# A change to a kernel

A Trainium2 kernel in Tile for eight cores. Each change is traced through the code before it is run; then its result is given, and at the end why.

## The inputs

From the reference program:

~~~python
kernel_name = 'mk_perceiver_d1_seqx_r8_78c792'
~~~

The reference program's inputs, by name, type and shape, before any split over the cores:

~~~text
x: bfloat16 [16, 64, 512]
ctx_4096: bfloat16 [16, 128, 512]
L0_xattn_Wq: bfloat16 [4096, 512]
L0_xattn_Wk: bfloat16 [1024, 512]
L0_xattn_Wv: bfloat16 [1024, 512]
L0_xattn_Wd: bfloat16 [512, 4096]
L0_attn_Wq: bfloat16 [512, 512]
L0_attn_bq: bfloat16 [512]
L0_attn_Wk: bfloat16 [512, 512]
L0_attn_bk: bfloat16 [512]
L0_attn_Wv: bfloat16 [512, 512]
L0_attn_bv: bfloat16 [512]
L0_attn_Wo: bfloat16 [512, 512]
L0_attn_bo: bfloat16 [512]
L0_ffn_W_base: bfloat16 [512, 512]
L0_ffn_b_base: bfloat16 [512]
L0_ffn_W_gate: bfloat16 [8, 512]
L0_ffn_W_thr: bfloat16 [1, 512]
L0_ffn_b_thr: bfloat16 [1]
L0_ffn_A: bfloat16 [8, 16, 512]
L0_ffn_B: bfloat16 [8, 512, 16]
~~~

## The kernel

This version passes the check below.

~~~python
import contextlib
import ml_dtypes
import numpy as np
import concourse.bass as bass
from concourse import mybir
from concourse.kernels.custom_comms.operand import DstId, remote_transfer
from concourse.libnrt import PhysicalAddress, get_dma_mask_from_physical, logical_to_physical_core_id
BF = mybir.dt.bfloat16
F32 = mybir.dt.float32
AF = mybir.ActivationFunctionType
OP = mybir.AluOpType
AX = mybir.AxisListType.X
GROUPS = [list(range(8))]
NEG = -1.0e30
HG = ("core_b", "hbm")
def input_shard_spec():
    return {
        "x": ("core_a", None, None),
        "ctx_4096": ("core_a", None, None),
        "L0_xattn_Wq": (HG, None),
        "L0_xattn_Wk": (HG, None),
        "L0_xattn_Wv": (HG, None),
        "L0_xattn_Wd": (None, HG),
    }
def _consts():
    p = np.arange(128)
    inv = 1.0 / 10000.0 ** (np.arange(0, 128, 2, dtype=np.float32) / 128.0)
    ang = np.arange(64, dtype=np.float32)[:, None] * inv[None, :]
    cos = np.concatenate([np.cos(ang), np.cos(ang)], 1).T
    sin = np.concatenate([np.sin(ang), np.sin(ang)], 1).T
    key = np.arange(64)
    mask = np.where(key[None, :] <= (p % 64)[:, None], 0.0, NEG)
    big = np.concatenate([cos, sin, mask], 1).astype(ml_dtypes.bfloat16)
    pm = np.stack([(p % 32 < 16), (p % 32 >= 16)], 1).astype(np.float32)
    return big, pm
def _phys(arm, rank):
    return logical_to_physical_core_id(arm.logical - arm.logical % 8 + rank, arm.node_id_4, trn_type="TRN2")
def _writes(arm, ranks, per_write):
    me, taken, out = _phys(arm, arm.logical % 8), 0, []
    for r in ranks:
        dst = _phys(arm, r)
        free = get_dma_mask_from_physical(me, dst) & ~taken
        mine = [e for e in range(16) if free >> e & 1][:per_write]
        assert len(mine) == per_write
        mask = sum(1 << e for e in mine)
        taken |= mask
        out.append((r, PhysicalAddress.from_phys(dst), mask))
    return out
def kernel(tc, ins, outs):
    nc = tc.nc
    out = outs[0]
    big_np, pm_np = _consts()
    big_d = nc.inline_tensor(big_np, name="c_big")
    pm_d = nc.inline_tensor(pm_np, name="c_pm")
    ctx, x = ins["ctx_4096"], ins["x"]
    xf = x[:, :, :].flatten_outer_dims()
    outf = out[:, :, :].flatten_outer_dims()
    scale1 = 128.0 ** -0.5
    scale2 = 0.25
    pid = nc.sync.partition_id()
    with tc.sbuf_pool(name="w", bufs=1) as sp, tc.sbuf_pool(name="wk", bufs=2) as wk:
        def T(shape, dt, name):
            return sp.tile(shape, dt, name=name)
        def W(shape, dt, name):
            return wk.tile(shape, dt, name=name)
        ident = T([128, 128], BF, "ident")
        cx = T([128, 4, 512], BF, "cx")
        xs = T([128, 4, 512], BF, "xs")
        wkT = T([128, 4, 256], BF, "wkT")
        wvT = T([128, 4, 256], BF, "wvT")
        wqT = T([128, 4, 1024], BF, "wqT")
        wdT = T([128, 8, 512], BF, "wdT")
        big = T([128, 192], BF, "big")
        pm = T([128, 2], F32, "pm")
        xo = T([128, 512], BF, "xo")
        xr = xf.rearrange("(t p) d -> p t d", p=128)
        nc.gpsimd.memset(ident[:], 1.0)
        nc.gpsimd.affine_select(out=ident[:], in_=ident[:], pattern=[[-1, 128]], compare_op=OP.is_equal, fill=0.0, base=0, channel_multiplier=1)
        for t in range(4):
            (nc.scalar if t % 2 else nc.sync).dma_start(out=cx[:, t, :], in_=ctx[2 * t:2 * t + 2, 0:64, :])
        nc.sync.dma_start(out=xs[:, 0:2, :], in_=xr[:, 0:2, :])
        nc.sync.dma_start_transpose(out=wkT[:], in_=ins["L0_xattn_Wk"][:, :])
        nc.sync.dma_start(out=xs[:, 2:4, :], in_=xr[:, 2:4, :])
        mhalf = T([128, 1], F32, "mhalf")
        vbd = T([128, 2, 16, 34], BF, "vbd")
        nc.gpsimd.memset(vbd[:], 0.0)
        nc.sync.dma_start_transpose(out=wvT[:], in_=ins["L0_xattn_Wv"][:, :])
        nc.sync.dma_start(out=big[:], in_=big_d[:, :])
        nc.sync.dma_start_transpose(out=wqT[:, :, 0:512], in_=ins["L0_xattn_Wq"][0:512, :])
        nc.sync.dma_start_transpose(out=wqT[:, :, 512:1024], in_=ins["L0_xattn_Wq"][512:1024, :])
        for i in range(2):
            nc.sync.dma_start_transpose(out=wdT[:, 4 * i:4 * i + 4, :], in_=ins["L0_xattn_Wd"][:, 512 * i:512 * i + 512])
        wT = {}
        for nm in ("L0_attn_Wo", "L0_attn_Wq", "L0_attn_Wk", "L0_attn_Wv", "L0_ffn_W_base"):
            wT[nm] = T([128, 4, 512], BF, "T" + nm)
            nc.sync.dma_start_transpose(out=wT[nm][:], in_=ins[nm][:, :])
        gt = T([16, 512], BF, "gt")
        nc.gpsimd.memset(gt[:], 0.0)
        nc.sync.dma_start(out=gt[0:8, :], in_=ins["L0_ffn_W_gate"][:, :])
        nc.sync.dma_start(out=gt[8:9, :], in_=ins["L0_ffn_W_thr"][:, :])
        wgx = T([128, 4, 144], BF, "wgx")
        nc.sync.dma_start_transpose(out=wgx[:, :, 0:128], in_=ins["L0_ffn_A"][:, :, :].rearrange("e r d -> (e r) d"))
        nc.sync.dma_start_transpose(out=wgx[:, :, 128:144], in_=gt[:])
        bnat = T([128, 8, 4, 16], BF, "bnat")
        nc.sync.dma_start(out=bnat[:], in_=ins["L0_ffn_B"][:, :, :].rearrange("e (p j) r -> p e j r", j=4))
        brow = T([1, 5, 512], BF, "brow")
        for i, nm in enumerate(("L0_attn_bq", "L0_attn_bk", "L0_attn_bo", "L0_ffn_b_base", "L0_attn_bv")):
            nc.sync.dma_start(out=brow[:, i, :], in_=ins[nm][:].unsqueeze(0))
        grow = T([1, 144], BF, "grow")
        nc.gpsimd.memset(grow[:], 0.0)
        nc.sync.dma_start(out=grow[:, 136:137], in_=ins["L0_ffn_b_thr"][:].unsqueeze(0))
        ones = T([1, 128], BF, "ones")
        nc.gpsimd.memset(ones[:], 1.0)
        nc.sync.dma_start(out=pm[:], in_=pm_d[:, :])
        nc.sync.dma_start(out=xo[:], in_=xf[bass.ds((pid % 4) * 128, 128), :])
        cosT, sinT, mask64 = big[:, 0:64], big[:, 64:128], big[:, 128:192]
        maskb = mask64.unsqueeze(1).to_broadcast([128, 8, 64])
        nc.gpsimd.memset(mhalf[:], -0.5)
        nc.gpsimd.memset(vbd[0:64, :, :, 32:33], 1.0)
        nc.gpsimd.memset(vbd[64:128, :, :, 33:34], 1.0)
        def rstd_of(mv, n, tag):
            ve = W([128, n], F32, "ve" + tag)
            nc.vector.tensor_scalar(out=ve[:], in0=mv[:, :, 1], scalar1=1e-5, scalar2=None, op0=OP.add)
            rs = W([128, n], F32, "rs" + tag)
            nc.gpsimd.tensor_tensor(out=rs[:], in0=ve[:], in1=mhalf[:].to_broadcast([128, n]), op=OP.pow)
            return rs
        def rope_mul(dst, src, tab, eng=None):
            (eng or nc.vector).tensor_tensor(out=dst, in0=src, in1=tab.unsqueeze(1).to_broadcast([128, 8, 64]), op=OP.mult)
        every = [T([128, 8, 256], BF, f"every{c}") for c in range(2)]
        PIECE = [(0, 0, 256), (1, 0, 128), (1, 128, 256)]
        part = [T([128, 4, b - a], BF, f"part{i}") for i, (c, a, b) in enumerate(PIECE)]
        rcv = [T([128, 4, b - a], BF, f"rcv{i}") for i, (c, a, b) in enumerate(PIECE)]
        bT = T([128, 512], BF, "bT")
        wo2 = T([128, 4, 512], BF, "wo2")
        stack = contextlib.ExitStack()
        with tc.psum_pool(name="pa", bufs=2) as pa, tc.psum_pool(name="ps", bufs=2) as pss, \
                tc.psum_pool(name="po", bufs=1) as pot, tc.psum_pool(name="pc", bufs=1) as pac, \
                tc.manual_schedule(engines={mybir.EngineType.PE, mybir.EngineType.DVE, mybir.EngineType.Activation, mybir.EngineType.Pool}):
            def transpose4(dst, src, t, pool, tag, eng):
                pt = pool.tile([128, 4, 128], BF, name="pt", tag=tag)
                for k in range(4):
                    nc.tensor.transpose(pt[:, k, :], src[:, t, k * 128:(k + 1) * 128], ident[:])
                if eng == "v":
                    nc.vector.tensor_copy(dst[:, :, t, :], pt[:])
                else:
                    nc.scalar.copy(dst[:, :, t, :], pt[:])
            cT = T([128, 4, 4, 128], BF, "cT")
            xn = T([128, 4, 512], BF, "xn")
            xT = T([128, 4, 4, 128], BF, "xT")
            k1 = T([128, 2, 512], BF, "k1")
            k2 = T([128, 2, 512], BF, "k2")
            V = T([128, 4, 2, 128], BF, "V")
            wz_ = T([128, 512], BF, "wz_")
            nc.vector.memset(wz_[:], 0.0)
            warm = pot.tile([128, 512], F32, name="warm", tag="po0")
            for _ in range(6):
                nc.tensor.matmul(warm[:], lhsT=wz_[:, 0:128], rhs=wz_[:], start=True, stop=True)
            for t in range(4):
                transpose4(cT, cx, t, (pa, pss)[t // 2], ("pa", "ps")[t // 2], "sv"[t % 2])
            def k_proj(g):
                pk = pa.tile([128, 512], F32, name="pk", tag="pa")
                for k in range(4):
                    nc.tensor.matmul(pk[:], lhsT=wkT[:, k, g * 128:g * 128 + 128], rhs=cT[:, k, :, :],
                                     start=(k == 0), stop=(k == 3))
                return pk
            kbs, krs = [T([128, 8, 64], BF, f"kb{g}") for g in range(2)], [T([128, 8, 64], BF, f"kr{g}") for g in range(2)]
            flat = lambda a: a.rearrange("p a b -> p (a b)")
            def k_ev(g, pk):
                nc.scalar.copy(flat(kbs[g][:]), pk[:])
                nc.scalar.activation(flat(krs[g][0:64]), pk[64:128, :], AF.Copy, scale=-1.0)
                nc.scalar.copy(flat(krs[g][64:128]), pk[0:64, :])
            def k_fin(g):
                ck = W([128, 8, 64], BF, "ck")
                rope_mul(ck[:], kbs[g][:], cosT)
                nc.vector.tensor_tensor(out=k1[:, g, :], in0=flat(ck[:]), in1=flat(skx[g][:]), op=OP.add)
            def k_swap(g):
                nc.scalar.copy(k2[0:64, g, :], k1[64:128, g, :])
                nc.scalar.activation(k2[64:128, g, :], k1[0:64, g, :], AF.Copy, scale=-1.0)
            skx = {}
            def k_sin(g):
                skx[g] = W([128, 8, 64], BF, "sk")
                rope_mul(skx[g][:], krs[g][:], sinT, nc.gpsimd)
            pvx = {}
            def proj_v(u, js=(0, 1)):
                if js[0] == 0:
                    pvx[u] = pot.tile([128, 2, 256], F32, name="pv", tag=f"po{u}")
                pv = pvx[u]
                for j in js:
                    for k in range(4):
                        nc.tensor.matmul(pv[:, j, :], lhsT=cT[:, k, 2 * u + j, :], rhs=wvT[:, k, :],
                                         start=(j == 0 and k == 0), stop=(k == 3), skip_group_check=True)
                return pv
            def v_ev(u, pv):
                nc.scalar.copy(V[:, 2 * u:2 * u + 2, :, :].rearrange("p a b c -> p a (b c)"), pv[:])
            mv = T([128, 4, 2], F32, "mv1")
            st = T([128, 4, 6], F32, "st1")
            def x_stats(*ts):
                for t in ts:
                    nc.vector.bn_stats(st[:, t, :], xs[:, t, :])
            def x_aggr(*ts):
                for t in ts:
                    nc.vector.bn_aggr(mv[:, t, :], st[:, t, :])
            def x_norm(t, rs):
                nc.vector.tensor_scalar(out=xn[:, t, :], in0=xs[:, t, :], scalar1=mv[:, t, 0:1], scalar2=rs[:, t % 2:t % 2 + 1],
                                        op0=OP.subtract, op1=OP.mult)
            x_stats(0, 1)
            x_aggr(0, 1)
            rs0 = rstd_of(mv[:, 0:2, :], 2, "a")
            pk0 = k_proj(0)
            k_ev(0, pk0)
            pk1 = k_proj(1)
            k_ev(1, pk1)
            x_stats(2, 3)
            x_aggr(2, 3)
            rs1 = rstd_of(mv[:, 2:4, :], 2, "a")
            k_sin(0)
            pv0 = proj_v(0)
            x_norm(0, rs0)
            x_norm(1, rs0)
            x_norm(2, rs1)
            x_norm(3, rs1)
            proj_v(1, (0,))
            transpose4(xT, xn, 0, pss, "ps", "v")
            transpose4(xT, xn, 1, pss, "ps", "s")
            transpose4(xT, xn, 2, pac, "acc0", "v")
            transpose4(xT, xn, 3, pac, "acc1", "s")
            pv1 = proj_v(1, (1,))
            k_fin(0)
            k_sin(1)
            v_ev(0, pv0)
            QA = T([128, 4, 8, 2, 64], BF, "QA")
            QB = T([128, 4, 8, 2, 64], BF, "QB")
            OT = T([128, 4, 8, 2, 64], BF, "OT")
            acc = [None, None]
            qbx, pqx = {}, {}
            def q_mm(h):
                pq = pqx[h] = pa.tile([128, 512], F32, name="pq", tag="pa")
                for k in range(4):
                    nc.tensor.matmul(pq[:], lhsT=wqT[:, k, h * 128:h * 128 + 128], rhs=xT[:, k, :, :],
                                     start=(k == 0), stop=(k == 3))
            def q_ev(h):
                qb = qbx[h] = W([128, 8, 64], BF, "qb")
                nc.scalar.copy(qb[:].rearrange("p a b -> p (a b)"), pqx[h][:])
            def q_rope(h):
                hp, hh = h // 2, h % 2
                rope_mul(QB[:, hp, :, hh, :], qbx[h][:], sinT, nc.vector if hh and hp in (0, 3) else nc.gpsimd)
                rope_mul(QA[:, hp, :, hh, :], qbx[h][:], cosT)
            Sx, ex, pnx, pTx, ptx = {}, {}, {}, {}, {}
            def scores(hp):
                S = Sx[hp] = pss.tile([128, 8, 64], F32, name="S", tag="ps")
                g = hp // 2
                nc.tensor.matmul(S[:].rearrange("p a b -> p (a b)"), lhsT=ident[:], rhs=maskb, start=True, stop=False)
                for b in range(8):
                    nc.tensor.matmul(S[:, b, :], lhsT=QA[:, hp, b, :, :], rhs=k1[:, g, b * 64:b * 64 + 64],
                                     start=False, stop=False)
                    nc.tensor.matmul(S[:, b, :], lhsT=QB[:, hp, b, :, :], rhs=k2[:, g, b * 64:b * 64 + 64],
                                     start=False, stop=(b == 7))
            dx = {}
            mxx = {}
            def mxd(hp):
                mx_d(hp, True, True)
            def mx_d(hp, first, second):
                S = Sx[hp]
                if first:
                    mx = mxx[hp] = W([128, 8], F32, "mx")
                    nc.vector.tensor_reduce(out=mx[:], in_=S[:], axis=AX, op=OP.max)
                if not second:
                    return
                mx = mxx[hp]
                d = dx[hp] = W([128, 8, 64], F32, "d")
                nc.vector.tensor_tensor(out=d[:], in0=S[:], in1=mx[:].unsqueeze(2).to_broadcast([128, 8, 64]), op=OP.subtract)
            mbx = {}
            def mxn(hp):
                mb = mbx[hp] = W([128, 8], BF, "mb")
                nc.vector.tensor_reduce(out=mb[:], in_=Sx[hp][:], axis=AX, op=OP.max, negate=True)
            def msub(hp):
                nc.tensor.matmul(Sx[hp][:].rearrange("p a b -> p (a b)"), lhsT=ident[:],
                                 rhs=mbx[hp][:].unsqueeze(2).to_broadcast([128, 8, 64]), start=False, stop=True, skip_group_check=True)
            def expo(hp):
                e = ex[hp] = W([128, 8, 64], BF, "e")
                nc.scalar.activation(e[:], (dx if hp in dx else Sx)[hp][:], AF.Exp, scale=scale1)
            smx = {}
            def snorm(hp, eng):
                snorm_s(hp)
                snorm_p(hp, eng)
            def snorm_s(hp):
                e = ex[hp]
                sm = smx[hp] = W([128, 8], F32, "sm")
                nc.vector.tensor_reduce(out=sm[:], in_=e[:], axis=AX, op=OP.add)
            def snorm_p(hp, eng):
                e, sm = ex[hp], smx[hp]
                r = W([128, 8], F32, "r")
                nc.vector.reciprocal(r[:], sm[:])
                pn = pnx[hp] = W([128, 8, 64], BF, "pn")
                eng.tensor_tensor(out=pn[:], in0=e[:], in1=r[:].unsqueeze(2).to_broadcast([128, 8, 64]), op=OP.mult)
            def ptrans(hp):
                ptp = (pot if hp < 2 else pss).tile([128, 4, 128], BF, name="ptp", tag="po0" if hp < 2 else "ps")
                pnf = pnx[hp][:].rearrange("p (t u) c -> p t (u c)", u=2)
                for t in range(4):
                    nc.tensor.transpose(ptp[:, t, :], pnf[:, t, :], ident[:])
                ptx[hp] = ptp
            def pt_ev(hp):
                pT = pTx[hp] = W([128, 4, 128], BF, "pT")
                nc.scalar.copy(pT[:], ptx[hp][:])
            def attend(hp):
                g = hp // 2
                pos = [pot.tile([128, 4, 2, 64], F32, name="po", tag=f"po{par}") for par in range(2)]
                for t in range(4):
                    for par in range(2):
                        nc.tensor.matmul(pos[par][:, t, :, :], lhsT=V[par * 64:par * 64 + 64, t, g, :],
                                         rhs=pTx[hp][par * 64:par * 64 + 64, t, :], start=True, stop=True)
                nc.scalar.copy(OT[:, :, 2 * hp:2 * hp + 2, 0, :], pos[0][:])
                if hp < 3:
                    nc.scalar.copy(OT[:, :, 2 * hp:2 * hp + 2, 1, :], pos[1][:])
                else:
                    nc.vector.tensor_copy(OT[:, :, 2 * hp:2 * hp + 2, 1, :], pos[1][:])
            def outproj(c, hp, ts=range(4), ps=(0, 1)):
                for p in ps:
                    for t in ts:
                        for h in (2 * hp, 2 * hp + 1):
                            nc.tensor.matmul(acc[c][p][:, t, :], lhsT=OT[:, t, h, :, :], rhs=wdT[:, h, c * 256 + p * 128:c * 256 + p * 128 + 128],
                                             start=(h == 0 and t == 0), stop=(h == 7), skip_group_check=True)
            def wo_mm(i, pw=None):
                pw = pw or pss.tile([128, 512], F32, name="pw", tag="ps")
                for c in range(4):
                    nc.tensor.matmul(pw[32 * c:32 * c + 32, :], lhsT=ident[32 * i:32 * i + 32, 32 * i:32 * i + 32],
                                     rhs=wT["L0_attn_Wo"][32 * i:32 * i + 32, c, :], start=True, stop=True, tile_position=(32 * i, 32 * c))
                pwx[i] = pw
            pwx = {}
            def wo_ev(i):
                nc.scalar.copy(wo2[:, i, :], pwx[i][:])
            q_mm(0)
            q_ev(0)
            q_mm(1)
            q_rope(0)
            q_ev(1)
            k_swap(0)
            q_mm(2)
            q_rope(1)
            k_fin(1)
            q_ev(2)
            q_mm(3)
            scores(0)
            q_rope(2)
            q_ev(3)
            v_ev(1, pv1)
            q_mm(4)
            q_rope(3)
            mxd(0)
            q_mm(5)
            q_ev(4)
            expo(0)
            scores(1)
            k_swap(1)
            q_rope(4)
            acc[0] = [pac.tile([128, 4, 128], F32, name="acc", tag=f"acc{u}") for u in range(2)]
            snorm(0, nc.vector)
            q_ev(5)
            mxd(1)
            q_mm(6)
            q_rope(5)
            ptrans(0)
            q_ev(6)
            pt_ev(0)
            q_mm(7)
            q_rope(6)
            expo(1)
            q_ev(7)
            attend(0)
            snorm_s(1)
            q_rope(7)
            snorm_p(1, nc.vector)
            scores(2)
            wo_mm(0, pa.tile([128, 512], F32, name="pw", tag="pa"))
            wo_ev(0)
            scores(3)
            mxn(2)
            outproj(0, 0, (0,))
            ptrans(1)
            pt_ev(1)
            mxn(3)
            outproj(0, 0, (1,))
            msub(2)
            expo(2)
            outproj(0, 0, (2, 3))
            acc[1] = [pa.tile([128, 4, 128], F32, name="acc1", tag="pa") for u in range(2)]
            attend(1)
            msub(3)
            snorm(2, nc.vector)
            expo(3)
            outproj(1, 0)
            bnj = T([128, 4, 8, 16], BF, "bnj")
            nc.gpsimd.tensor_copy(bnj[:].rearrange("p j e r -> p e j r"), bnat[:])
            cc = stack.enter_context(tc.collective(replica_groups=GROUPS, shared_outs=[r[:] for r in rcv + every], sems=5))
            outproj(0, 1, (0,))
            ptrans(2)
            pt_ev(2)
            snorm(3, nc.vector)
            outproj(0, 1, (1, 2, 3))
            attend(2)
            outproj(1, 1)
            ptrans(3)
            pt_ev(3)
            outproj(0, 2)
            attend(3)
            outproj(1, 2)
            outproj(0, 3, ps=(0,))
            nc.vector.tensor_copy(part[0][:, :, 0:128], acc[0][0][:])
            outproj(0, 3, ps=(1,))
            nc.scalar.copy(part[0][:, :, 128:256], acc[0][1][:])
            def send():
                for arm in tc.SwitchCoreId([mybir.EngineType.Pool]):
                    rank = arm.logical % 8
                    for c in range(3):
                        cc.remote_dma_fused([
                            remote_transfer(dst_ids=[DstId(rid=pa.rid, pnc=pa.pnc)], dma_engine_mask=mask, remote_sem=cc.sems[c].sem,
                                            src=part[c][:, r % 4, :], dst=rcv[c][:, rank % 4, :])
                            for r, pa, mask in _writes(arm, range(rank - rank % 4, rank - rank % 4 + 4), 4)])
            outproj(1, 3, ps=(0,))
            nc.vector.tensor_copy(part[1][:], acc[1][0][:])
            outproj(1, 3, ps=(1,))
            nc.scalar.copy(part[2][:], acc[1][1][:])
            send()
            for c in range(3):
                cc.wait_inc(cc.sems[c], 16, acquire=[rcv[c][:]])
        with tc.psum_pool(name="p2", bufs=1, reuse_waits="tile") as p2, \
                tc.manual_schedule(engines={mybir.EngineType.PE, mybir.EngineType.DVE, mybir.EngineType.Activation}):
            def bank(tag, shape, name, dt=F32):
                return p2.tile(shape, dt, name=name, tag=tag)
            def keep_warm(tag, n):
                pw = bank(tag, [128, 512], "warm2")
                for _ in range(n):
                    nc.tensor.matmul(pw[:], lhsT=ident[:], rhs=wT["L0_attn_Wv"][:, 0, :], start=True, stop=True)
            def acc_mm(ps, lhsT, rhs, start=False):
                nc.tensor.matmul(ps, lhsT=lhsT, rhs=rhs, start=start, stop=True, skip_group_check=True)
            HALF = [slice(0, 256), slice(256, 512)]
            psc = [bank(t, [128, 4, 2, 64], "s2") for t in "BF"]
            px = [bank(t, [128, 256], "px") for t in "AE"]
            for i, t in ((1, "C"), (2, "H")):
                wo_mm(i, bank(t, [128, 512], "pw"))
                wo_ev(i)
            for c in range(2):
                acc_mm(px[c][:], ident[:], xo[:, HALF[c]], start=True)
            def qk_bias(ps, i):
                for c in range(4):
                    acc_mm(ps[c // 2][:, c % 2, :], brow[:, i, c * 128:c * 128 + 128], ones[:], start=(c % 2 == 0))
            def s_mask(tag):
                if tag in "DG":
                    psc.append(bank(tag, [128, 4, 2, 64], "s2"))
                acc_mm(psc["BFDG".index(tag)][:].rearrange("p a b c -> p (a b c)"), ident[:], maskb, start=True)
            pk = [bank(t, [128, 2, 128], "pk2") for t in "DG"]
            qk_bias(pk, 1)
            def ln_T(st, tag, tags, filler):
                mv = W([128, 2], F32, "mv" + tag)
                nc.vector.bn_aggr(mv[:], st[:].rearrange("p a b -> p (a b)"))
                rs = W([128, 1], F32, "rs" + tag)
                ve = W([128, 1], F32, "ve" + tag)
                nc.vector.tensor_scalar(out=ve[:], in0=mv[:, 1:2], scalar1=1e-5, scalar2=None, op0=OP.add)
                nc.gpsimd.tensor_tensor(out=rs[:], in0=ve[:], in1=mhalf[:], op=OP.pow)
                filler()
                nm = W([128, 1], F32, "nm" + tag)
                nc.vector.tensor_scalar(out=nm[:], in0=mv[:, 0:1], scalar1=-1.0, scalar2=None, op0=OP.mult)
                y = W([128, 512], BF, "y" + tag)
                nc.vector.tensor_scalar(out=y[:, HALF[0]], in0=px[0][:], scalar1=mv[:, 0:1], scalar2=None, op0=OP.subtract)
                nc.scalar.activation(y[:, HALF[1]], px[1][:], AF.Identity, bias=nm[:])
                dg = W([128, 128], BF, "dg" + tag)
                nc.vector.tensor_scalar(out=dg[:], in0=ident[:], scalar1=rs[:], scalar2=None, op0=OP.mult)
                yT = T([128, 4, 128], BF, "yT" + tag)
                for u in range(2):
                    pt = bank(tags[u], [128, 2, 128], "pt")
                    for k in range(2):
                        acc_mm(pt[:, k, :], y[:, (2 * u + k) * 128:(2 * u + k + 1) * 128], dg[:], start=(k == 0))
                    if u:
                        nc.scalar.copy(yT[:, 2:4, :], pt[:])
                    else:
                        nc.vector.tensor_copy(yT[:, 0:2, :], pt[:])
                return yT
            def fill_b():
                wo_mm(3, bank("C", [128, 512], "pw"))
                wo_ev(3)
                keep_warm("H", 5)
            def fill_c():
                ptb = bank("D", [128, 4, 128], "ptb", BF)
                for j in range(4):
                    nc.tensor.transpose(ptb[:, j, :], bnj[:, j, :, :], ident[:])
                nc.scalar.copy(bT[:].rearrange("p (a j) -> p j a", j=4), ptb[:])
                keep_warm("H", 5)
            st = W([128, 2, 6], F32, "stb")
            for t in "BF":
                s_mask(t)
            for i, (c, a, b) in enumerate(PIECE):
                for r in range(4):
                    acc_mm(px[c][:, a:b], ident[:], rcv[i][:, r, :])
                if b == 256:
                    nc.vector.bn_stats(st[:, c, :], px[c][:])
            x2T = ln_T(st, "b", "CH", fill_b)
            def qk_mm(ps, nm):
                for c in range(4):
                    for k in range(4):
                        acc_mm(ps[c // 2][:, c % 2, :], wT[nm][:, k, c * 128:c * 128 + 128], x2T[:, k, :])
            qk_mm(pk, "L0_attn_Wk")
            pq = [bank(t, [128, 2, 128], "pq2") for t in "CH"]
            qk_bias(pq, 0)
            qk_mm(pq, "L0_attn_Wq")
            kp = T([128, 4, 2, 2, 64], BF, "kp")
            for u in range(2):
                pkv = pk[u][:].rearrange("p c (b q) -> p c b q", b=2)
                for par in range(2):
                    dst = kp[:, 2 * u:2 * u + 2, :, par, :]
                    if u:
                        nc.scalar.activation(dst, pkv, AF.Copy, scale=pm[:, par:par + 1])
                    else:
                        nc.vector.tensor_scalar(out=dst, in0=pkv, scalar1=pm[:, par:par + 1], scalar2=None, op0=OP.mult)
            q2 = T([128, 4, 128], BF, "q2")
            nc.vector.tensor_copy(q2[:, 0:2, :], pq[0][:])
            nc.scalar.copy(q2[:, 2:4, :], pq[1][:])
            for t in "DG":
                s_mask(t)
            for i0 in (0, 2):
                for c in range(4):
                    for i in (i0, i0 + 1):
                        for b in range(2):
                            acc_mm(psc[i][b * 64:b * 64 + 64, c, :, :], q2[32 * i:32 * i + 32, c, b * 64:b * 64 + 64],
                                   kp[32 * i:32 * i + 32, c, b, :, :])
            pv = bank("C", [128, 16, 2, 16], "pv2")
            pvf = pv[:].rearrange("p a b c -> p (a b c)")
            def v_mm(k):
                acc_mm(pvf, x2T[:, k, :], wT["L0_attn_Wv"][:, k, :], start=(k == 0))
            S8 = [psc[i][:].rearrange("p a b c -> p (a b) c") for i in range(4)]
            mxs = [T([128, 8], BF, f"mx2{i}") for i in range(4)]
            es = [T([128, 4, 128], BF, f"e2{i}") for i in range(4)]
            pTs = [T([128, 4, 128], BF, f"pT2{i}") for i in range(4)]
            osb = T([128, 4, 4, 2, 16], BF, "osb")
            oT = T([128, 4, 128], BF, "oT")
            def mx_(i):
                nc.vector.tensor_reduce(out=mxs[i][:], in_=S8[i], axis=AX, op=OP.max, negate=True)
            def m_(i):
                acc_mm(S8[i], ident[:], mxs[i][:].unsqueeze(2).to_broadcast([128, 8, 64]))
            def e_(i):
                nc.scalar.activation(es[i][:].rearrange("p c (a b) -> p (c a) b", a=2), S8[i], AF.Exp, scale=scale2)
            ptps = {}
            def t_(i):
                ptp = ptps[i] = bank("HBFD"[i], [128, 4, 128], "ptp2", BF)
                for c in range(4):
                    nc.tensor.transpose(ptp[:, c, :], es[i][:, c, :], ident[:])
            def te_(i, eng):
                (nc.vector.tensor_copy if eng == "v" else nc.scalar.copy)(pTs[i][:], ptps[i][:])
            def v_(b):
                for par in range(2):
                    (nc.scalar.copy if b else nc.vector.tensor_copy)(vbd[par * 64:par * 64 + 64, b, :, par * 16:par * 16 + 16], pv[b * 64:b * 64 + 64, :, par, :])
            po2 = {}
            def o_(i, tile, base):
                po2[i] = tile[:, base:base + 4, :]
                for c in range(4):
                    for b in range(2):
                        nc.tensor.matmul(tile[b * 64:b * 64 + 64, base + c, :], lhsT=pTs[i][:, c, b * 64:b * 64 + 64],
                                         rhs=vbd[:, b, c * 4 + i, :], start=True, stop=True)
            def n_(i, tile):
                r = T([128, 8, 2], F32, f"rr{i}")
                nc.vector.reciprocal(r[:], tile[:, :, 32:34])
                nc.vector.tensor_tensor(out=osb[:, i:i + 2, :, :, :].rearrange("p i c u d -> p (i c) u d"),
                                        in0=tile[:, :, 0:32].rearrange("p c (u d) -> p c u d", u=2),
                                        in1=r[:].unsqueeze(3).to_broadcast([128, 8, 2, 16]), op=OP.mult)
            def o_trans(ii, tag, eng):
                pto = bank(tag, [128, len(ii), 128], "pto", BF)
                for j, i in enumerate(ii):
                    nc.tensor.transpose(pto[:, j, :], osb[:, i, :, :, :].rearrange("p c u d -> p (c u d)"), ident[:])
                (nc.vector.tensor_copy if eng == "v" else nc.scalar.copy)(oT[:, ii[0]:ii[-1] + 1, :], pto[:])
            def out_mm(ii, c):
                for i in ii:
                    acc_mm(px[c][:], oT[:, i, :], wo2[:, i, HALF[c]])
            for i in range(4):
                mx_(i)
            v_mm(0)
            v_mm(1)
            v_mm(2)
            m_(0)
            e_(0)
            v_mm(3)
            m_(1)
            e_(1)
            acc_mm(pvf, ones[:], brow[:, 4, :])
            m_(2)
            e_(2)
            v_(0)
            t_(0)
            te_(0, "v")
            m_(3)
            e_(3)
            v_(1)
            t_(1)
            te_(1, "s")
            t_(2)
            te_(2, "v")
            t_(3)
            te_(3, "v")
            keep_warm("H", 2)
            pg0 = bank("C", [128, 8, 34], "po2a")
            o_(0, pg0, 0)
            o_(1, pg0, 4)
            n_(0, pg0)
            pg2 = bank("G", [128, 8, 34], "po2b")
            o_(2, pg2, 0)
            o_(3, pg2, 4)
            n_(2, pg2)
            keep_warm("H", 1)
            for c in range(2):
                acc_mm(px[c][:], ones[:], brow[:, 2, HALF[c]])
            o_trans([0, 1], "B", "s")
            keep_warm("H", 1)
            o_trans([2, 3], "F", "v")
            pg = bank("C", [128, 128 + 8], "pg")
            pgt = bank("G", [128, 1], "pgt")
            acc_mm(pgt[:], ones[:], grow[:, 136:137], start=True)
            for c in range(2):
                out_mm([0, 1], c)
            st = W([128, 2, 6], F32, "stc")
            for c in range(2):
                out_mm([2, 3], c)
                nc.vector.bn_stats(st[:, c, :], px[c][:])
            x3T = ln_T(st, "c", "HD", fill_c)
            for k in range(4):
                acc_mm(pg[:], x3T[:, k, :], wgx[:, k, 0:136], start=(k == 0))
            for k in range(4):
                acc_mm(pgt[:], x3T[:, k, :], wgx[:, k, 136:137])
            for c in range(2):
                acc_mm(px[c][:], ones[:], brow[:, 3, HALF[c]])
            for c in range(2):
                for k in range(4):
                    acc_mm(px[c][:], x3T[:, k, :], wT["L0_ffn_W_base"][:, k, HALF[c]])
            te = T([128, 1], F32, "te")
            nc.scalar.activation(te[:], pgt[:], AF.Exp, scale=-1.0)
            gm = T([128, 1], F32, "gm")
            nc.vector.tensor_reduce(out=gm[:], in_=pg[:, 128:136], axis=AX, op=OP.max, negate=True)
            ge = T([128, 8], F32, "ge")
            gs = T([128, 1], F32, "gs")
            nc.scalar.activation(ge[:], pg[:, 128:136], AF.Exp, bias=gm[:], accum_out=gs[:])
            nc.vector.tensor_scalar(out=te[:], in0=te[:], scalar1=1.0, scalar2=8.0, op0=OP.add, op1=OP.mult)
            th = T([128, 1], F32, "th")
            nc.vector.reciprocal(th[:], te[:])
            ts_ = T([128, 1], F32, "ts_")
            nc.vector.tensor_tensor(out=ts_[:], in0=th[:], in1=gs[:], op=OP.mult)
            wv = T([128, 8], F32, "wv")
            nc.vector.tensor_scalar(out=wv[:], in0=ge[:], scalar1=ts_[:], scalar2=0.0, op0=OP.subtract, op1=OP.max)
            hw = T([128, 8, 16], BF, "hw")
            nc.vector.tensor_tensor(out=hw[:], in0=pg[:, 0:128].rearrange("p (e r) -> p e r", e=8),
                                    in1=wv[:].unsqueeze(2).to_broadcast([128, 8, 16]), op=OP.mult)
            pth = bank("F", [128, 128], "pth", BF)
            nc.tensor.transpose(pth[:], hw[:].rearrange("p e r -> p (e r)"), ident[:])
            ws = T([128, 1], F32, "ws")
            nc.vector.tensor_reduce(out=ws[:], in_=wv[:], axis=AX, op=OP.add)
            wz = T([128, 1], F32, "wz")
            nc.vector.scalar_tensor_tensor(out=wz[:], in0=ws[:], scalar=0.0, in1=ws[:], op0=OP.is_equal, op1=OP.add)
            hT = T([128, 128], BF, "hT")
            nc.vector.tensor_copy(hT[:], pth[:])
            wr = T([128, 1], F32, "wr")
            nc.vector.reciprocal(wr[:], wz[:])
            wr2 = T([128, 1], F32, "wr2")
            nc.vector.tensor_scalar(out=wr2[:], in0=wr[:], scalar1=2.0, scalar2=None, op0=OP.mult)
            yo = [T([128, 256], BF, f"yo{c}") for c in range(2)]
            pm_ = [bank(t, [128, 256], "pmoe") for t in "BD"]
            ysum = [T([128, 256], F32, f"ys{c}") for c in range(2)]
            for c in range(2):
                nc.tensor.matmul(pm_[c][:], lhsT=hT[:], rhs=bT[:, HALF[c]], start=True, stop=True)
            for c in range(2):
                nc.scalar.copy(ysum[c][:], px[c][:])
            for c in range(2):
                nc.vector.scalar_tensor_tensor(out=yo[c][:], in0=pm_[c][:], scalar=wr2[:], in1=ysum[c][:], op0=OP.mult, op1=OP.add)
            incs = [cc.remote_dma_broadcast_einops(every[c][:], yo[c][:], remote_sem=cc.sems[3 + c], repeat="R p f -> S p R f")
                    for c in range(2)]
            for c in range(2):
                cc.wait_inc(cc.sems[3 + c], incs[c], acquire=[every[c][:]])
            stack.close()
            for c in range(2):
                nc.sync.dma_start(out=outf[:, c * 256:c * 256 + 256].rearrange("(t p) d -> p t d", p=128), in_=every[c][:])
~~~

## The check

Each version is built for the chip and then run in the instruction-level simulator with its race detector on. The run must end, and the outputs must be finite and agree with the reference within bounds. A version can fail by a data race, a semaphore race, a deadlock, NaN or inf, wrong values, a read of memory that it has not written, or a refusal by the build. The simulator fills memory that was never written with NaN and refuses most reads of bytes that still belong to an earlier tile. Tile gives a tile its slot at its first write; tiles of one tag take their slots in the order in which the code first writes them, while other ready work may be reordered; a deadlock over slots is found when the kernel is built.

## Change 1, to the kernel above

~~~diff
--- before.py
+++ after.py
@@ -320,12 +320,13 @@
                         for h in (2 * hp, 2 * hp + 1):
                             nc.tensor.matmul(acc[c][p][:, t, :], lhsT=OT[:, t, h, :, :], rhs=wdT[:, h, c * 256 + p * 128:c * 256 + p * 128 + 128],
                                              start=(h == 0 and t == 0), stop=(h == 7), skip_group_check=True)
-            def wo_mm(i, pw=None):
+            def wo_mm(j, pw=None):
                 pw = pw or pss.tile([128, 512], F32, name="pw", tag="ps")
-                for c in range(4):
-                    nc.tensor.matmul(pw[32 * c:32 * c + 32, :], lhsT=ident[32 * i:32 * i + 32, 32 * i:32 * i + 32],
-                                     rhs=wT["L0_attn_Wo"][32 * i:32 * i + 32, c, :], start=True, stop=True, tile_position=(32 * i, 32 * c))
-                pwx[i] = pw
+                for r in range(4):
+                    i, c = 2 * (j % 2) + r // 2, 2 * (j // 2) + r % 2
+                    nc.tensor.matmul(pw[32 * r:32 * r + 32, :], lhsT=ident[32 * i:32 * i + 32, 32 * i:32 * i + 32],
+                                     rhs=wT["L0_attn_Wo"][32 * i:32 * i + 32, c, :], start=True, stop=True, tile_position=(32 * i, 32 * r))
+                pwx[j] = pw
             pwx = {}
             def wo_ev(i):
                 nc.scalar.copy(wo2[:, i, :], pwx[i][:])
@@ -434,7 +435,7 @@
             def acc_mm(ps, lhsT, rhs, start=False):
                 nc.tensor.matmul(ps, lhsT=lhsT, rhs=rhs, start=start, stop=True, skip_group_check=True)
             HALF = [slice(0, 256), slice(256, 512)]
-            psc = [bank(t, [128, 4, 2, 64], "s2") for t in "BF"]
+            psc = [bank(t, [128, 2, 2, 2, 64], "s2") for t in "BF"]
             px = [bank(t, [128, 256], "px") for t in "AE"]
             for i, t in ((1, "C"), (2, "H")):
                 wo_mm(i, bank(t, [128, 512], "pw"))
@@ -446,8 +447,8 @@
                     acc_mm(ps[c // 2][:, c % 2, :], brow[:, i, c * 128:c * 128 + 128], ones[:], start=(c % 2 == 0))
             def s_mask(tag):
                 if tag in "DG":
-                    psc.append(bank(tag, [128, 4, 2, 64], "s2"))
-                acc_mm(psc["BFDG".index(tag)][:].rearrange("p a b c -> p (a b c)"), ident[:], maskb, start=True)
+                    psc.append(bank(tag, [128, 2, 2, 2, 64], "s2"))
+                acc_mm(psc["BFDG".index(tag)][:].rearrange("p i c a k -> p (i c a k)"), ident[:], maskb, start=True)
             pk = [bank(t, [128, 2, 128], "pk2") for t in "DG"]
             qk_bias(pk, 1)
             def ln_T(st, tag, tags, filler):
@@ -494,16 +495,13 @@
                 if b == 256:
                     nc.vector.bn_stats(st[:, c, :], px[c][:])
             x2T = ln_T(st, "b", "CH", fill_b)
-            def qk_mm(ps, nm):
-                for c in range(4):
+            def qk_mm(ps, nm, u):
+                for c in (2 * u, 2 * u + 1):
                     for k in range(4):
-                        acc_mm(ps[c // 2][:, c % 2, :], wT[nm][:, k, c * 128:c * 128 + 128], x2T[:, k, :])
-            qk_mm(pk, "L0_attn_Wk")
-            pq = [bank(t, [128, 2, 128], "pq2") for t in "CH"]
-            qk_bias(pq, 0)
-            qk_mm(pq, "L0_attn_Wq")
+                        acc_mm(ps[u][:, c % 2, :], wT[nm][:, k, c * 128:c * 128 + 128], x2T[:, k, :])
             kp = T([128, 4, 2, 2, 64], BF, "kp")
-            for u in range(2):
+            q2 = T([128, 4, 128], BF, "q2")
+            def k_mask(u):
                 pkv = pk[u][:].rearrange("p c (b q) -> p c b q", b=2)
                 for par in range(2):
                     dst = kp[:, 2 * u:2 * u + 2, :, par, :]
@@ -511,112 +509,123 @@
                         nc.scalar.activation(dst, pkv, AF.Copy, scale=pm[:, par:par + 1])
                     else:
                         nc.vector.tensor_scalar(out=dst, in0=pkv, scalar1=pm[:, par:par + 1], scalar2=None, op0=OP.mult)
-            q2 = T([128, 4, 128], BF, "q2")
-            nc.vector.tensor_copy(q2[:, 0:2, :], pq[0][:])
-            nc.scalar.copy(q2[:, 2:4, :], pq[1][:])
-            for t in "DG":
-                s_mask(t)
-            for i0 in (0, 2):
-                for c in range(4):
-                    for i in (i0, i0 + 1):
-                        for b in range(2):
-                            acc_mm(psc[i][b * 64:b * 64 + 64, c, :, :], q2[32 * i:32 * i + 32, c, b * 64:b * 64 + 64],
-                                   kp[32 * i:32 * i + 32, c, b, :, :])
-            pv = bank("C", [128, 16, 2, 16], "pv2")
-            pvf = pv[:].rearrange("p a b c -> p (a b c)")
+            def s_mm(ch):
+                for ip in range(2):
+                    for c in range(2):
+                        for q in range(2):
+                            i, cc_ = 2 * ip + q, 2 * ch + c
+                            for b in range(2):
+                                acc_mm(psc[2 * ch + q][b * 64:b * 64 + 64, ip, c, :, :], q2[32 * i:32 * i + 32, cc_, b * 64:b * 64 + 64],
+                                       kp[32 * i:32 * i + 32, cc_, b, :, :])
             def v_mm(k):
                 acc_mm(pvf, x2T[:, k, :], wT["L0_attn_Wv"][:, k, :], start=(k == 0))
-            S8 = [psc[i][:].rearrange("p a b c -> p (a b) c") for i in range(4)]
             mxs = [T([128, 8], BF, f"mx2{i}") for i in range(4)]
             es = [T([128, 4, 128], BF, f"e2{i}") for i in range(4)]
             pTs = [T([128, 4, 128], BF, f"pT2{i}") for i in range(4)]
-            osb = T([128, 4, 4, 2, 16], BF, "osb")
+            osb = T([128, 2, 8, 2, 16], BF, "osb")
             oT = T([128, 4, 128], BF, "oT")
-            def mx_(i):
-                nc.vector.tensor_reduce(out=mxs[i][:], in_=S8[i], axis=AX, op=OP.max, negate=True)
-            def m_(i):
-                acc_mm(S8[i], ident[:], mxs[i][:].unsqueeze(2).to_broadcast([128, 8, 64]))
-            def e_(i):
-                nc.scalar.activation(es[i][:].rearrange("p c (a b) -> p (c a) b", a=2), S8[i], AF.Exp, scale=scale2)
+            S8 = lambda x: psc[x][:].rearrange("p i c a k -> p (i c a) k")
+            def mx_(x):
+                nc.vector.tensor_reduce(out=mxs[x][:], in_=S8(x), axis=AX, op=OP.max, negate=True)
+            def m_(x):
+                acc_mm(S8(x), ident[:], mxs[x][:].unsqueeze(2).to_broadcast([128, 8, 64]))
+            def e_(x):
+                nc.scalar.activation(es[x][:].rearrange("p c (a b) -> p (c a) b", a=2), S8(x), AF.Exp, scale=scale2)
             ptps = {}
-            def t_(i):
-                ptp = ptps[i] = bank("HBFD"[i], [128, 4, 128], "ptp2", BF)
-                for c in range(4):
-                    nc.tensor.transpose(ptp[:, c, :], es[i][:, c, :], ident[:])
-            def te_(i, eng):
-                (nc.vector.tensor_copy if eng == "v" else nc.scalar.copy)(pTs[i][:], ptps[i][:])
+            def t_(x):
+                ptp = ptps[x] = bank("HBFD"[x], [128, 4, 128], "ptp2", BF)
+                for j in range(4):
+                    nc.tensor.transpose(ptp[:, j, :], es[x][:, j, :], ident[:])
+            def te_(x, eng):
+                (nc.vector.tensor_copy if eng == "v" else nc.scalar.copy)(pTs[x][:], ptps[x][:])
             def v_(b):
                 for par in range(2):
                     (nc.scalar.copy if b else nc.vector.tensor_copy)(vbd[par * 64:par * 64 + 64, b, :, par * 16:par * 16 + 16], pv[b * 64:b * 64 + 64, :, par, :])
-            po2 = {}
-            def o_(i, tile, base):
-                po2[i] = tile[:, base:base + 4, :]
-                for c in range(4):
+            def o_(x, tile):
+                ch, q = x // 2, x % 2
+                for j in range(4):
+                    i, c = 2 * (j // 2) + q, 2 * ch + j % 2
                     for b in range(2):
-                        nc.tensor.matmul(tile[b * 64:b * 64 + 64, base + c, :], lhsT=pTs[i][:, c, b * 64:b * 64 + 64],
+                        nc.tensor.matmul(tile[b * 64:b * 64 + 64, i * 2 + j % 2, :], lhsT=pTs[x][:, j, b * 64:b * 64 + 64],
                                          rhs=vbd[:, b, c * 4 + i, :], start=True, stop=True)
-            def n_(i, tile):
-                r = T([128, 8, 2], F32, f"rr{i}")
+            def n_(ch, tile):
+                r = T([128, 8, 2], F32, f"rr{ch}")
                 nc.vector.reciprocal(r[:], tile[:, :, 32:34])
-                nc.vector.tensor_tensor(out=osb[:, i:i + 2, :, :, :].rearrange("p i c u d -> p (i c) u d"),
-                                        in0=tile[:, :, 0:32].rearrange("p c (u d) -> p c u d", u=2),
+                nc.vector.tensor_tensor(out=osb[:, ch, :, :, :], in0=tile[:, :, 0:32].rearrange("p c (u d) -> p c u d", u=2),
                                         in1=r[:].unsqueeze(3).to_broadcast([128, 8, 2, 16]), op=OP.mult)
-            def o_trans(ii, tag, eng):
-                pto = bank(tag, [128, len(ii), 128], "pto", BF)
-                for j, i in enumerate(ii):
-                    nc.tensor.transpose(pto[:, j, :], osb[:, i, :, :, :].rearrange("p c u d -> p (c u d)"), ident[:])
-                (nc.vector.tensor_copy if eng == "v" else nc.scalar.copy)(oT[:, ii[0]:ii[-1] + 1, :], pto[:])
-            def out_mm(ii, c):
-                for i in ii:
-                    acc_mm(px[c][:], oT[:, i, :], wo2[:, i, HALF[c]])
-            for i in range(4):
-                mx_(i)
+            def o_trans(ch, tag, eng):
+                pto = bank(tag, [128, 2, 128], "pto", BF)
+                for ip in range(2):
+                    nc.tensor.transpose(pto[:, ip, :], osb[:, ch, 4 * ip:4 * ip + 4, :, :].rearrange("p c u d -> p (c u d)"), ident[:])
+                (nc.vector.tensor_copy if eng == "v" else nc.scalar.copy)(oT[:, 2 * ch:2 * ch + 2, :], pto[:])
+            def out_mm(ch, c):
+                for j in (2 * ch, 2 * ch + 1):
+                    acc_mm(px[c][:], oT[:, j, :], wo2[:, j, HALF[c]])
+            pq = [bank(t, [128, 2, 128], "pq2") for t in "CH"]
+            qk_mm(pk, "L0_attn_Wk", 0)
+            k_mask(0)
+            qk_bias(pq, 0)
+            qk_mm(pq, "L0_attn_Wq", 0)
+            nc.scalar.copy(q2[:, 0:2, :], pq[0][:])
+            qk_mm(pk, "L0_attn_Wk", 1)
+            k_mask(1)
+            s_mm(0)
+            mx_(0)
+            qk_mm(pq, "L0_attn_Wq", 1)
+            nc.vector.tensor_copy(q2[:, 2:4, :], pq[1][:])
+            mx_(1)
+            pv = bank("C", [128, 16, 2, 16], "pv2")
+            pvf = pv[:].rearrange("p a b c -> p (a b c)")
+            s_mask("D")
+            s_mask("G")
             v_mm(0)
+            m_(0)
+            e_(0)
+            s_mm(1)
+            mx_(2)
+            mx_(3)
+            m_(1)
+            e_(1)
             v_mm(1)
             v_mm(2)
-            m_(0)
-            e_(0)
+            t_(0)
             v_mm(3)
-            m_(1)
-            e_(1)
             acc_mm(pvf, ones[:], brow[:, 4, :])
             m_(2)
             e_(2)
-            v_(0)
-            t_(0)
+            t_(1)
+            v_(1)
             te_(0, "v")
+            te_(1, "v")
             m_(3)
             e_(3)
-            v_(1)
-            t_(1)
-            te_(1, "s")
+            v_(0)
             t_(2)
             te_(2, "v")
             t_(3)
-            te_(3, "v")
-            keep_warm("H", 2)
+            te_(3, "s")
             pg0 = bank("C", [128, 8, 34], "po2a")
-            o_(0, pg0, 0)
-            o_(1, pg0, 4)
+            o_(0, pg0)
+            o_(1, pg0)
             n_(0, pg0)
             pg2 = bank("G", [128, 8, 34], "po2b")
-            o_(2, pg2, 0)
-            o_(3, pg2, 4)
-            n_(2, pg2)
+            o_(2, pg2)
+            o_(3, pg2)
+            n_(1, pg2)
             keep_warm("H", 1)
             for c in range(2):
                 acc_mm(px[c][:], ones[:], brow[:, 2, HALF[c]])
-            o_trans([0, 1], "B", "s")
+            o_trans(0, "B", "s")
             keep_warm("H", 1)
-            o_trans([2, 3], "F", "v")
+            o_trans(1, "F", "v")
             pg = bank("C", [128, 128 + 8], "pg")
             pgt = bank("G", [128, 1], "pgt")
             acc_mm(pgt[:], ones[:], grow[:, 136:137], start=True)
             for c in range(2):
-                out_mm([0, 1], c)
+                out_mm(0, c)
             st = W([128, 2, 6], F32, "stc")
             for c in range(2):
-                out_mm([2, 3], c)
+                out_mm(1, c)
                 nc.vector.bn_stats(st[:, c, :], px[c][:])
             x3T = ln_T(st, "c", "HD", fill_c)
             for k in range(4):
~~~

### Trace

1. The hunks, in order.
 - `wo_mm(j, ...)`: row block `i` and column chunk `c` now vary with `r`. It touches `pw` and the meaning of `wo2[:, j, :]`.
 - `psc` and `s_mask`: shape `[128, 4, 2, 64]` becomes `[128, 2, 2, 2, 64]` on tags B, F, D, G.
 - `qk_mm` takes a half `u`; `k_mask(u)` replaces the inline mask loop.
 - `s_mm(ch)` replaces the score loop; bank `psc[2*ch+q]` holds `i = 2*ip+q`.
 - `osb` becomes `[128, 2, 8, 2, 16]`; `o_`, `n_`, `o_trans` and `out_mm` are reindexed by `ch`.
 - The call sequence on PE, DVE and Activation is reordered. One `keep_warm("H", 2)` goes, and two evacuation engines change.

2. Does `wo_mm` build the layout that `out_mm` multiplies? For j=0, r=0..3 gives (i,c) = (0,0),(0,1),(1,0),(1,1). For j=1 it gives (2,0),(2,1),(3,0),(3,1). For j=3 it gives (2,2),(2,3),(3,2),(3,3). On the other side, `o_` writes column `i * 2 + j % 2` with `c = 2 * ch + j % 2`. `o_trans(ch)` transposes `osb[:, ch, 4 * ip:4 * ip + 4]`, so blocks r=0..3 are i = 2ip + r//2 and c = 2ch + r%2. The result lands in `oT[:, 2*ch+ip, :]`, so j = 2ch+ip, j%2 = ip and j//2 = ch. The two lists are equal for all four j.

3. Are the `wo_mm` operands legal? `lhsT` and `rhs` both start at partition 32i, and the output starts at 32r; `tile_position=(32 * i, 32 * r)` matches both. N=512 fp32 fills one bank. Each matmul has `start=True`, whose clear covers only its own 32-partition quadrant, so it cannot affect another r.

4. A new feature is that two row tiles write one `pw`: r=0,1 come from i, r=2,3 from i+1. The Trainium skill (PSUM) quotes a vendor warning that different row tiles may not access one bank at the same time. Its measured collision, however, is for one bank × quadrant, and here every r owns a different quadrant. No byte or quadrant is shared. The warning at bank level stays as a residual doubt.

5. Score layout. For ch=0, the first trip ip=0,c=0,q=0 writes `psc[0][.., 0, 0]` from `q2[0:32, 0]`. The next, q=1, writes `psc[1][.., 0, 0]` from `q2[32:64, 0]`. A middle trip, ip=1,c=0,q=0, writes `psc[0][.., 1, 0]` from `q2[64:96, 0]`. The last, ch=1,ip=1,c=1,q=1, writes `psc[3][.., 1, 1]` from `q2[96:128, 3]`. Every (i, chunk) pair occurs once. The output is `[64, 2, 64]` and so is the `kp` slice.

6. Can row tiles collide there? In bank B, i=0 writes for ip=0 and i=2 writes for ip=1, in the same quadrants. Between the last i=0 write (c=1,q=0,b=1) and the first i=2 write stand two i=1 matmuls into bank F. The Trainium skill (TensorE) says that matmuls in different row groups may run concurrently, and the PSUM page says that two row tiles in one bank × quadrant raise a collision. The old loop kept one row tile per bank; this loop does not. The byte ranges differ (`ip` selects columns 0-255 or 256-511), so no value is overwritten by ordering. This is a real hazard on the chip. The printed check names a race detector, but no printed line shows that it models row tiles of one PE queue against each other. The question stays open.

7. Do the written bits hold? B and F get `s_mask` with `start=True` before `ln_T`. D and G get it before `s_mm(1)`, through `s_mask("D")` and `s_mask("G")`, which append `psc[2]` and `psc[3]`. That is also the order `"BFDG".index(tag)` needs. `s_mm` and `m_` use `start=False` and accumulate over written columns.

8. Tag reuse for D and G: they hold `pk[0]` and `pk[1]`. Their readers are `k_mask(0)` on DVE and `k_mask(1)` on Activation. Both stand before `s_mask("D")` in the code and need only `qk_mm(pk, ..., 0)` and `(..., 1)`, which precede on PE. No cycle.

9. Tags C and H: `pq` follows the `pt` tiles of `ln_T`. `qk_bias(pq, 0)` writes both halves, with a start at c=0 and c=2; then each half accumulates. `pq[0]` is read by `nc.scalar.copy(q2[:, 0:2, :], ...)` before `v_mm(0)` first writes `pv` in C. `pq[1]` is read by the DVE copy into `q2[:, 2:4, :]` before `t_(0)` takes H.

10. Are `kp` and `q2` written before `s_mm` reads them? `s_mm(0)` needs chunks 0,1: `k_mask(0)` and the Activation copy are earlier. `s_mm(1)` needs chunks 2,3: `k_mask(1)` and the DVE copy are earlier. `pv` and `pvf` are closure names assigned before the first call of `v_mm` or `v_`.

11. Softmax and transposes. `S8(x)` is `[128, 8, 64]`, which matches `mxs[x]` and the view of `es[x]`. Column j of `es[x]` is (ip, c). `o_` decodes `i = 2 * (j // 2) + q`, `c = 2 * ch + j % 2`, and reads `vbd[:, b, c * 4 + i, :]`, the head slot the old loop used for the same (i, c).

12. Tags of `t_`: `t_(1)` takes B after `e_(0)`, `t_(2)` takes F after `e_(1)`, and `t_(3)` takes D after `e_(2)`. Each earlier reader is already placed. `pg0` takes C after `v_(1)` and `v_(0)`; `pg2` takes G after `e_(3)`. `o_trans` takes B and F after `te_(1)` and `te_(2)`.

13. Could the in-order engines deadlock? DVE runs k_mask(0), mx_(0), the q2 copy, mx_(1), mx_(2), mx_(3), te_(0), te_(1), v_(0), te_(2). Activation runs the q2 copy, k_mask(1), e_(0), e_(1), e_(2), v_(1), e_(3), te_(3). On PE, `m_(0)` waits for mx_(0), `s_mm(1)` for the DVE q2 copy, and `m_(1)` for mx_(1); all need only earlier PE work. `t_(0)` needs e_(0), and `t_(3)` needs e_(3), which needs `m_(3)`, earlier on PE. Every wait points backwards in the code, so there is no cycle.

14. Normalisation: `n_(0, pg0)` and `n_(1, pg2)` write `osb[:, 0]` and `osb[:, 1]` whole, from 8 columns all written by two `o_` calls (i even, then i odd). Names `rr0` and `rr1` are distinct. `osb` keeps 512 elements, so space does not grow.

15. Weighing. Indexing, written bits, slots and engine order all close. The riskiest new access is `acc_mm(psc[2 * ch + q]...)`, where row tiles i and i+2 share a bank and its quadrants. Their columns are disjoint by `ip`, and all come from one PE queue, so a byte-level race detector has nothing to report. If the check models row-tile bank conflicts, step 6 fails as a race, and step 4 might too. The forecast is a pass, with that conflict as the main alternative.

Verdict before the run: it passes the check (chance of passing: 66 in 100).

### Result

The version failed with a data race.

~~~text
concourse.bass_interp.WorkerRaceCondition: Worker process crashed during simulation: 1 (exit code 1), 2 (exit code 1), 3 (exit code 1), 4 (exit code 1), 5 (exit code 1), 6 (exit code 1), 7 (exit code 1), 8 (exit code 1)
Worker 1 raised bass_rust.PsumBankConflict: PSUM bank conflict (core 0): PE WRITE(s2_2294) and the earlier PE WRITE(s2_2294) both use PSUM bank 0, partitions 0-31, and nothing orders them: the earlier instruction is PE instruction #836 and engine PE is only synchronized with PE instructions through #810. PSUM collision: two Tensor Engine matmuls from different row tiles (stationary operands at SBUF partitions 0 and 64, tiling mode 32x64) write the same PSUM bank quadrant (partitions 0-63 and 0-63) without ordering. The PE array runs different row tiles of one tiling mode concurrently; on trn2  [cut]
Prior Instruction I-2424 :  PE Matmult out=[dt.float32@s2_2294_set+128:[[512, 64], [1, 128]]] in=[dt.bfloat16@kp_2369_set+256:[[1024, 32], [1, 128]], dt.bfloat16@q2_2370_set+128:[[512, 32], [1, 64]]] start_tensor_calc=False stop_tensor_calc=True tile_size=(32, 64) tile_position=(0, 0) ldweights=False  layer=timed_kernel
Current Instruction I-2428 :  PE Matmult out=[dt.float32@s2_2294_set+256:[[512, 64], [1, 128]]] in=[dt.bfloat16@kp_2369_set+65536:[[1024, 32], [1, 128]], dt.bfloat16@q2_2370_set+32768:[[512, 32], [1, 64]]] start_tensor_calc=False stop_tensor_calc=True tile_size=(32, 64) tile_position=(64, 0) ldweights=False  layer=timed_kernel
Prior Instruction Traceback:
File "kernel.py", line 572, in kernel
s_mm(0)
File "kernel.py", line 518, in s_mm
acc_mm(psc[2 * ch + q][b * 64:b * 64 + 64, ip, c, :, :], q2[32 * i:32 * i + 32, cc_, b * 64:b * 64 + 64],
File "kernel.py", line 436, in acc_mm
nc.tensor.matmul(ps, lhsT=lhsT, rhs=rhs, start=start, stop=True, s
~~~

## Trying a fix

Step 6 found it: with b=0, PE I-2424 (i=0, rows 0) and I-2428 (i=2, rows 64) write `s2_2294` in partitions 0-63, unordered. The message is cut after "on trn2". Giving i and i+2 separate partition halves removes the shared quadrants without waits; `o_` must follow.

~~~diff
--- before.py
+++ after.py
@@ -516,5 +516,5 @@
                             i, cc_ = 2 * ip + q, 2 * ch + c
                             for b in range(2):
-                                acc_mm(psc[2 * ch + q][b * 64:b * 64 + 64, ip, c, :, :], q2[32 * i:32 * i + 32, cc_, b * 64:b * 64 + 64],
+                                acc_mm(psc[2 * ch + q][ip * 64:ip * 64 + 64, b, c, :, :], q2[32 * i:32 * i + 32, cc_, b * 64:b * 64 + 64],
                                        kp[32 * i:32 * i + 32, cc_, b, :, :])
             def v_mm(k):
@@ -547,5 +547,5 @@
                     i, c = 2 * (j // 2) + q, 2 * ch + j % 2
                     for b in range(2):
-                        nc.tensor.matmul(tile[b * 64:b * 64 + 64, i * 2 + j % 2, :], lhsT=pTs[x][:, j, b * 64:b * 64 + 64],
+                        nc.tensor.matmul(tile[b * 64:b * 64 + 64, i * 2 + j % 2, :], lhsT=pTs[x][:, 2 * b + j % 2, j // 2 * 64:j // 2 * 64 + 64],
                                          rhs=vbd[:, b, c * 4 + i, :], start=True, stop=True)
             def n_(ch, tile):
~~~

Each score bank keeps one row tile per quadrant: i=q in partitions 0-63, i=q+2 in 64-127. The mask depends on `p % 64` and is equal for both batches, so it still fits. After transposition, column block 2b+c and half ip are exactly what `o_` reads. Counts and space stay equal. The main risks are a bank-wide rule for row tiles, though the earlier `wo_mm` calls raised nothing, and a later hidden fault in the reordered tail. Chance of passing: 86 in 100.

The patched version passed the check.

The pass shows that the check accepts row tiles i=q and i=q+2 in one score bank when they write different partition halves, and that `o_` reads the matching blocks. The patched version was not run on a chip. The patch cures the fault by placement: it adds no wait and keeps the split by `ch` and the reordered calls. It gives up no part of the change. The two hunks were run only together.

## Why change 1 failed

The rule, from the message and the Trainium skill (PSUM), is that different row tiles of one tiling mode need ordering when they write one bank quadrant, even from one PE queue and at disjoint bytes.

Before the change the loop wrote `psc[i]`, so each score bank had one row tile and needed no such order.

A chip would be at risk: for such writes the PSUM page measured error 1004 at four or more columns, and these writes have 128.

The trace in hindsight. Step 6 found the row tiles and cited the rule. It then left the question open because "no printed line shows that it models row tiles". The check names a simulator with its race detector, and the PSUM page ranks this case as a hardware error, so a plain ordering test was available: nothing printed between ip=0 and ip=1 makes PE wait.

Step 15 was wrong to forecast a pass on the ground that "a byte-level race detector has nothing to report", since the detector used here does not go by bytes alone. The page's in-order start and completion of matmuls do not stop row tiles from overlapping.

Step 4's doubt about `wo_mm` is a separate matter. The patch does not touch `wo_mm`, and the patched version passed with it, so the checker accepts row tiles in different quadrants of one bank. The patched score banks rest on the same reading. For the chip, the vendor warning is at bank level while the measured collision is per quadrant, so the pass leaves both places unsettled.

Two smaller slips did not decide the result. Step 5 gives the `kp` slice the output's shape `[64, 2, 64]`, but it is `[32, 2, 64]`; only the free dimensions agree. Step 1 counts two changed evacuation engines, but there are four: `te_(1)`, `te_(3)` and both `q2` copies.

To carry over. When a change regroups small-K matmuls so that operands at different SBUF row groups share a PSUM bank, list the row tile of each write per bank quadrant. Where different row tiles of one tiling mode meet in one bank quadrant, give them separate quadrants or separate banks, or put a real wait or an explicit drain between them, even with disjoint columns on one PE queue. Separate banks also heed the vendor's bank-level warning.
